# A change to a kernel

A Trainium2 kernel in raw Bass. Each change is traced through the code before it is run; then its result is given, and at the end why.

## The inputs

From the reference program:

~~~python
kernel_name = 'mk_decoder_postln_d1_seqx_r8_881c36'
~~~

The reference program's inputs, by name, type and shape:

~~~text
x: float32 [64, 128, 128]
ctx_768: float32 [64, 120, 96]
mask_BxS2_bf1: bool [64, 120]
L0_attn_Wq: float32 [128, 128]
L0_attn_Wk: float32 [128, 128]
L0_attn_Wv: float32 [128, 128]
L0_xattn_g_norm: float32 [128]
L0_xattn_null_kv: float32 [2, 64]
L0_xattn_Wq: float32 [128, 1024]
L0_xattn_Wkv: float32 [96, 2048]
L0_xattn_Wout: float32 [1024, 128]
L0_xattn_g_out: float32 [128]
L0_ffn_Wg: float32 [8, 128]
L0_ffn_W1: float32 [8, 128, 512]
L0_ffn_W2: float32 [8, 256, 128]
~~~

## The kernel

This version passes the check below. Parts that the changes do not touch are left out, as marked.

~~~python
from contextlib import ExitStack
import concourse.bass as bass
from concourse import mybir
F32 = mybir.dt.float32
F32R = mybir.dt.float32r
BF16 = mybir.dt.bfloat16
I32 = mybir.dt.int32
U8 = mybir.dt.uint8
ALU = mybir.AluOpType
ACT = mybir.ActivationFunctionType
AX_X = mybir.AxisListType.X
B, T, D = 64, 128, 128
S2, C = 120, 96
H, E = 16, 64
KEYS = S2 + 1
CA = C + 2
NULL_ROW, MASK_ROW = C, C + 1
GB = 4
NG = B // GB
HH = H // 2
HB = HH // 2
X, K2, FI = 8, 2, 256
TOKENS = B * T
CAP = int(TOKENS * K2 * 1.25 / X)
SLOTS = X * CAP
# ... lines 26 to 35 stand in the diff
    def enter(self, i, start, per):
        self.loop = (i, start, per, self.n)
    def leave(self, turns):
        i, start, per, n0 = self.loop
        assert self.n - n0 == per, (self.n - n0, per)
        self.n, self.loop = n0 + per * turns, None
    def link(self, ins):
        ins.then_inc(self.sem, 1)
        self.n += 1
        if self.loop is None:
            self.eng.wait_ge(self.sem, self.n)
        else:
            i, start, per, _ = self.loop
            self.eng.wait_ge(self.sem, i * per + (self.n - start * per))
# ... lines 50 to 52 left out
def decoder(nc, x, ctx_in, mask, wq_s, wk_s, wv_s, g_norm, null_kv, wq_c, wkv, wout, g_out, wg, w1, w2, out):
    with ExitStack() as stack:
        def sb(name, shape, dt=F32):
            return stack.enter_context(nc.sbuf_tensor(name, shape, dt))
        def pair(name):
# ... lines 58 to 65 stand in the diff
        ident = sb("ident", [128, 128])
        causal = sb("causal", [T, T])
        before = sb("before", [128, 128], BF16)
# ... lines 69 to 75 stand in the diff
        G_hi, G_lo = sb("G_hi", [D, H, CA], F32R), sb("G_lo", [D, H, CA], F32R)
        wv_aug = sb("wv_aug", [CA, H * E])
        wv_hi, wv_lo = sb("wv_hi", [CA, H * E], F32R), sb("wv_lo", [CA, H * E], F32R)
        wout_sb = sb("wout_sb", [128, H * E // 128, D])
# ... lines 80 to 85 left out
        w1_all = sb("w1_all", [D, X, 2 * FI])
        w2_all = sb("w2_all", [128, X, FI // 128, D])
# ... lines 88 to 95 left out
        r1 = sb("r1", [T, GB, D])
        st6 = sb("st6", [T, GB, 6])
        mv1 = sb("mv1", [T, GB, 2])
        rs1, rn1 = sb("rs1", [T, GB]), sb("rn1", [T, 2, GB])
        lnt = sb("lnt", [T, 3, GB])
# ... lines 101 to 106 left out
        A = sb("A", [128, H, GB, T])
# ... lines 108 to 110 left out
        P = [sb(f"P{i}", [T, H, KEYS]) for i in range(2)]
        PT = sb("PT", [KEYS, HH, T])
        total = [sb(f"total{i}", [T, HH]) for i in range(2)]
        rec = [sb(f"rec{i}", [T, HH]) for i in range(2)]
        OT = sb("OT", [128, 8, T])
# ... lines 116 to 122 stand in the diff
        eq, L2 = sb("eq", [T, GB, X]), sb("L2", [T, GB, X])
        r12 = sb("r12", [T, 2, GB])
        oh = sb("oh", [T, 2, GB, X])
        picked = sb("picked", [T, GB, X], BF16)
        dlt, ex, gate = sb("dlt", [T, GB]), sb("ex", [T, GB]), sb("gate", [T, 2, GB])
        pos, taken = sb("pos", [T, GB, X]), sb("taken", [T, X])
        at = sb("at", [T, 2, GB, X])
# ... lines 130 to 140 stand in the diff
                       sS_masked r1_done r1_var x1_done x2_done mask_col picked_done rank_read slots_done dlt_done r2_var
                       probs_done probs_normed v_kept PT_kept a_kept OT_kept
                       xT_kept sA_kept sV_kept sP_done sPT_kept x1T_kept ctxT_kept x2T_kept logits_kept ex_done
                       out_rstd x1_rstd x2_rstd x1_saved x1T_split ctxT_split scatters_sent
                       dve_chain pool_chain act_chain waited""".split():
# ... lines 146 to 154 left out
            wqT, wkT = eb("wqT", [128, 8, D]), eb("wkT", [128, 8, CA])
        xgT_hi, xgT_lo = sb("xgT_hi", [D, SG], F32R), sb("xgT_lo", [D, SG], F32R)
# ... lines 157 to 177 stand in the diff
                return True, True, True
            c = GB * g + k
# ... lines 180 to 182 left out
        def routes(g):
            return not isinstance(g, int) or 1 <= g <= NG
# ... lines 185 to 188 left out
        def all_groups(eng, group, chain=None, links=0):
# ... lines 190 to 195 left out
            if chain:
                chain.leave(NG - 3)
            group(NG - 1)
# ... lines 199 to 204 stand in the diff
        def _(sp):
            sp.dma_start(x_raw[:], x[0:GB].rearrange("b t d -> t b d")).then_inc(s["x_in"], 16)
            for dst, src in ((wq_a[:], wq_s), (wk_a[:], wk_s), (wv_self[:], wv_s)):
                sp.dma_start(dst, src).then_inc(s["self_in"], 16)
            sp.dma_start(wg_sb[:], wg).then_inc(s["self_in"], 16)
            for dst, src in ((wq_sb[:], wq_c), (wk_aug[0:C, :], wkv[:, 0:H * E])):
                sp.dma_start(dst, src).then_inc(s["cross_in"], 16)
            sp.dma_start(mask_u8[:], mask).then_inc(s["mask_in"], 16)
            sp.wait_ge(s["zero_set"], 1)
            sp.dma_start(ctx_rows[0:S2, :, 0:C], ctx_in[0:GB].rearrange("b j c -> j b c")).then_inc(s["ctx_in"], 16)
            for dst, kv in ((wk_aug, 0), (wv_aug, 1)):
                sp.dma_start(dst[NULL_ROW:NULL_ROW + 1, :].rearrange("o (h e) -> o h e", h=H),
                             null_kv[kv:kv + 1, :].unsqueeze(1).broadcast_to([1, H, E])).then_inc(s["small_in"], 16)
            sp.dma_start(g_col[:], g_norm.rearrange("(d o) -> d o", o=1)).then_inc(s["small_in"], 16)
# ... lines 219 to 227 stand in the diff
            sp.dma_start(x_raw[:], x[GB:2 * GB].rearrange("b t d -> t b d")).then_inc(s["x_in"], 16)
            def group(g):
                def batches(dram, i):
                    part = dram[i * GB:(i + 1) * GB] if isinstance(i, int) else dram[bass.ds(i * GB, GB)]
                    return part.rearrange("b j c -> j b c")
                if more(g):
                    sp.wait_ge(s["ctxT_done"], g + 1)
                    sp.dma_start(ctx_rows[0:S2, :, 0:C], batches(ctx_in, g + 1)).then_inc(s["ctx_in"], 16)
                if routes(g):
# ... lines 237 to 243 stand in the diff
            group(0)
            group(1)
            with sp.Fori(2, NG - 2) as g:
                group(g)
            group(NG - 2)
# ... lines 249 to 273 stand in the diff
            out_rows = out.rearrange("b t d -> (b t) d")
            def token_pair(i):
                for u in range(2):
                    t = 2 * i + u
# ... lines 278 to 283 stand in the diff
                token_pair(i)
            for t in (NG - 2, NG - 1):
                sp.wait_ge(s["out_ready"], t + 1)
# ... lines 287 to 293 stand in the diff
            chain.link(pool.memset(ident[:], 0.0))
            pool.affine_select(out=ident[:], in_=ident[:], pattern=[[-1, 128]], compare_op=ALU.not_equal,
                               fill=1.0, base=0, channel_multiplier=1).then_inc(s["ident_set"], 1)
            pool.wait_ge(s["ident_set"], 1)
# ... lines 298 to 300 left out
            null_mark = ctx_rows[:, :, NULL_ROW:NULL_ROW + 1]
            chain.link(pool.affine_select(out=null_mark, in_=null_mark, pattern=[[0, GB], [0, 1]], compare_op=ALU.not_equal,
# ... lines 303 to 308 stand in the diff
            for t in (before, ones_b):
                chain.link(pool.memset(t[:], 1.0))
# ... lines 311 to 319 left out
            def rsqrt(dst, var, plus):
                alone(pool)
                chain.link(pool.tensor_scalar(plus, var, EPS, None, ALU.add))
                return pool.tensor_tensor(dst, plus, neg_half[:, 0:dst.shape[1]], ALU.pow)
            def self_norm(g):
# ... lines 325 to 329 left out
                rsqrt(rn1[:, 1, :], lnt[:, 2, :], lnt[:, 0, :]).then_inc(s["x1_rstd"], 1)
            def split(hi, lo, whole, done):
                alone(pool)
                chain.link(pool.tensor_copy(hi, whole))
# ... lines 334 to 340 stand in the diff
                part = P[par][:, HH * half:HH * (half + 1), :]
                pool.tensor_tensor(part, part, rec[half][:].unsqueeze(2).broadcast_to([T, HH, KEYS]),
                                   ALU.mult).then_inc(s["probs_normed"], 1)
            def scatter(b):
# ... lines 345 to 351 stand in the diff
                    c, p, q = live(g, k)
# ... lines 353 to 355 left out
                    if q:
                        pool.wait_ge(s["out_var"], GB * g + (k - 1))
                        rsqrt(rs_o[:], mv_o[:, 1:2], lne_o[:]).then_inc(s["out_rstd"], 1)
# ... lines 359 to 365 left out
                    if k == 1 and routes(g):
                        pool.wait_ge(s["r2_var"], g)
                        rsqrt(rs2[:], mv2[:, :, 1], lne2[:]).then_inc(s["x2_rstd"], 1)
                    if k == 1 and (not isinstance(g, int) or g < NG):
                        if routes(g):
                            pool.wait_ge(s["r2_done"], GB * g)
                        alone(pool)
# ... lines 373 to 427 stand in the diff
                return nc.scalar.activation(dst, src, ACT.Copy, **kw)
            def self_xT(g):
                act.wait_ge(s["xT_done"], g + 1)
                copy(xT[:].rearrange("p b t -> p (b t)"), ps_w[:, F, :]).then_inc(s["xT_kept"], 1)
            def self_AV(g):
                act.wait_ge(s["sA_done"], g + 1)
                copy(sA[:].rearrange("p b t -> p (b t)"), ps_w[:, F, :]).then_inc(s["sA_kept"], 1)
                act.wait_ge(s["sV_done"], g + 1)
                copy(sV[:].rearrange("p b t -> p (b t)"), ps_w[:, W, :]).then_inc(s["sV_kept"], 1)
# ... lines 437 to 451 left out
            def keep_A(g, heads):
                for h in heads:
                    act.wait_ge(s["a_done"], g * H + (h + 1))
                    nc.scalar.activation(A[:CA, h].rearrange("p b t -> p (b t)"), ps_w[:CA, bank_of(h), :], ACT.Identity,
                                         bias=row_bias[:, 0:1]).then_inc(s["a_kept"], 1)
# ... lines 457 to 472 left out
            def exp_half(cnt, k, half):
                act.wait_ge(s["shifted_done"], cnt + (half + 1))
                nc.scalar.activation(P[k % 2][:, HH * half:HH * (half + 1), :].rearrange("p h j -> p (h j)"),
                                     shifted[half][:].rearrange("p b h j -> p (b h j)"), ACT.Exp,
                                     scale=(rn1[:, 0, k:k + 1])).then_inc(s["probs_done"], 1)
# ... lines 478 to 534 left out
            all_groups(act, group)
# ... lines 536 to 541 stand in the diff
                    act.wait_ge(s["inp_done"], t + 1)
                    if not isinstance(t, int) or t >= 1:
                        act.wait_ge(s["hid_done"], t)
# ... lines 545 to 569 stand in the diff
            chain.link(v.tensor_copy(mask_f[:], mask_u8[:]))
            v.tensor_scalar(mask_f[:], mask_f[:], 1.0, -MASKED, ALU.subtract, ALU.mult).then_inc(s["setup_mask"], 1)
            dve.wait_ge(s["setup_T"], 4)
            chain.link(v.tensor_copy(maskT[:], ps_s[:S2, 1, 128:128 + B]))
# ... lines 574 to 580 stand in the diff
                chain.link(v.tensor_tensor(sS[:], ps_w[:, F, :].rearrange("p (b t) -> p b t", b=GB),
                                           causal[:].unsqueeze(1).broadcast_to([T, GB, T]), ALU.add))
                v.tensor_reduce(s_nmax[:], sS[:], AX_X, ALU.max, negate=True).then_inc(s["sS_masked"], 1)
            def self_residual(g):
                dve.wait_ge(s["sPV_done"], g + 1)
                dve.wait_ge(s["x_in"], g * 16 + 16)
# ... lines 587 to 614 left out
            dve.wait_ge(s["consts"], 1)
            self_mask(0)
            dve.wait_ge(s["small_in"], 16 * 5)
            for half in range(2):
                dve.wait_ge(s["setup_G"], half + 1)
                ps = ps_v if half == 0 else ps_t
                flat = shifted[0][:].rearrange("p b h j -> p (b h j)")[:, 0:HH * CA]
                whole = flat.rearrange("p (i b c) -> p b i c", b=2, c=CA)
                chain.link(v.tensor_scalar(whole, heads4(ps, D, CA), g_col[:, 0:1], float(E) ** -0.5, ALU.mult, ALU.mult))
# ... lines 624 to 638 stand in the diff
                chain.link(v.tensor_reduce(top[:], scores, AX_X, ALU.max))
                if p:
                    dve.wait_ge(s["probs_done"], cnt + (half - 1))
                v.tensor_tensor(shifted[half][:], scores, top[:].unsqueeze(3).broadcast_to([T, 2, HB, KEYS]),
                                ALU.subtract).then_inc(s["shifted_done"], 1)
            def sum_probs(m, par, half):
                dve.wait_ge(s["probs_done"], m)
                part = P[par][:, HH * half:HH * (half + 1), :]
# ... lines 647 to 649 left out
            def route_top2(g):
                dve.wait_ge(s["logits_kept"], g)
                revs = rev[:].unsqueeze(1).broadcast_to([T, GB, X])
                for j in range(2):
                    src = logits[:] if j == 0 else L2[:]
# ... lines 655 to 663 left out
            def route_ranks(g):
# ... lines 665 to 667 left out
                v.tensor_tensor(taken[:], taken[:], ranks[:, GB, :], ALU.add).then_inc(s["rank_read"], 1)
            def route_slots(g):
# ... lines 670 to 673 left out
                chain.link(v.reciprocal(gate[:, 0, :], gate[:, 0, :]))
                chain.link(v.tensor_reduce(place[:], at[:], AX_X, ALU.add))
                chain.link(v.tensor_tensor(gate[:, 1, :], ex[:], gate[:, 0, :], ALU.mult))
# ... lines 677 to 688 stand in the diff
                    cnt = 2 * GB * g + 2 * k
# ... lines 690 to 755 left out
            all_groups(dve, group, chain, DVE_LINKS)
            route_ranks(NG)
            route_slots(NG)
# ... lines 759 to 764 stand in the diff
                    dve.wait_ge(s["gates_done"], t + 1)
                    dve.wait_ge(s["gelu_done"], t + 1)
# ... lines 767 to 822 stand in the diff
            def turn(dst, src):
                rows = src.shape[0]
                return nc.tensor.transpose(dst, src, ident[:rows, :rows])
# ... lines 826 to 829 left out
            def self_xT(g):
                pe.wait_ge(s["x_in"], g * 16 + 16)
# ... lines 832 to 887 left out
            pe.wait_ge(s["cross_in"], 16 * 2)
            for j in range(8):
                last = turn(ps_v[:, j // 4, 128 * (j % 4):128 * (j % 4 + 1)], wq_sb[:, 128 * j:128 * (j + 1)])
            last.then_inc(s["setup_T"], 1)
            pe.wait_ge(s["small_in"], 16 * 5)
            for j in range(8):
                last = turn(ps_t[:, j // 4, CA * (j % 4):CA * (j % 4 + 1)], wk_aug[:, 128 * j:128 * (j + 1)])
            last.then_inc(s["setup_T"], 1)
# ... lines 896 to 901 stand in the diff
                for i in range(HB):
# ... lines 903 to 906 left out
                last.then_inc(s["setup_G"], 1)
# ... lines 908 to 930 left out
            def group(g):
                for k in range(GB):
                    c, p, q = live(g, k)
                    cnt = 2 * GB * g + 2 * k
                    done = GB * g + k
# ... lines 936 to 1025 left out
                    if k == 3 and more(g):
                        project(g + 1, range(10, H))
                        pe.wait_ge(s["a_kept"], g * H + (H + 15))
                    if k == 3 and routes(g):
# ... lines 1030 to 1033 left out
                        for b in range(GB + 1):
                            for a in range(min(b + 1, GB)):
# ... lines 1036 to 1050 stand in the diff
                pe.wait_ge(s["xg_lo_kept"], t + 1)
                if not isinstance(t, int) or t >= 1:
                    pe.wait_ge(s["hid_done"], t)
                for b in range(4):
# ... lines 1055 to 1057 left out
                    if b == 1:
                        last.then_inc(s["inp_done"], 1)
                last.then_inc(s["gates_done"], 1)
# ... lines 1061 to 1071 stand in the diff
                for u in range(2 * GPX):
                    t = 2 * GPX * i + u
                    if u % GPX == 0:
# ... lines 1075 to 1081 stand in the diff
            expert_pair(0)
            with pe.Fori(1, X // 2 - 1) as i:
# ... lines 1084 to 1091 stand in the diff
def kernel(**inputs):
    import numpy as _np
# ... lines 1094 to 1106 left out
~~~

## The check

Each version is built for the chip and then run in the instruction-level simulator with its race detector on. The run must end, and the outputs must be finite and agree with the reference within bounds. A version can fail by a data race, a semaphore race, a deadlock, NaN or inf, wrong values, a read of memory that it has not written, or a refusal by the build. The simulator fills memory that was never written with NaN and refuses most reads of bytes that still belong to an earlier tile.

## Change 1, to the kernel above

~~~diff
--- before.py
+++ after.py
@@ -26,10 +26,13 @@
 SG = 512
 GPX = CAP // SG
 MASKED = -float(2 ** 100)
-SKIP = float(2 * SLOTS)
+SKIP = 2 * SLOTS
 EPS = 1e-5
 BANK = 512
-assert CAP % SG == 0 and GPX % 2 == 1
+DW = D + 2
+FILL_ROWS = 1024
+RING = GPX
+assert CAP % SG == 0 and GPX % 2 == 1 and SKIP > TOKENS * K2
 class Chain:
     def __init__(self, eng, sem):
         self.eng, self.sem, self.n, self.loop = eng, sem, 0, None
@@ -58,8 +61,8 @@
             return stack.enter_context(nc.psum_tensor(name, [128, 2, BANK], F32))
         def sem(name):
             return stack.enter_context(nc.semaphore(name))
-        xs_d = nc.dram_tensor("routed_rows", [SLOTS, D], F32, kind="Internal").ap()
-        ys_d = nc.dram_tensor("expert_rows", [SLOTS, D], F32, kind="Internal").ap()
+        xs_d = nc.dram_tensor("routed_rows", [SLOTS, DW], F32, kind="Internal").ap()
+        ys_d = nc.dram_tensor("result_rows", [TOKENS * K2, D], F32, kind="Internal").ap()
         x2_d = nc.dram_tensor("tokens_x2", [TOKENS, D], F32, kind="Internal").ap()
         ps_s, ps_t, ps_v, ps_w = pair("ps_scores"), pair("ps_turned"), pair("ps_values"), pair("ps_work")
         W, F = 0, 1
@@ -69,7 +72,8 @@
         ones_b = sb("ones_b", [128, 128], BF16)
         rev = sb("rev", [128, X])
         neg_half = sb("neg_half", [128, GB])
-        zeros = sb("zeros", [128, 2048])
+        zeros = sb("zeros", [128, FILL_ROWS * D // 128])
+        unused = sb("unused", [128, FILL_ROWS // 128, DW])
         row_bias = sb("row_bias", [CA, 1])
         wqk = sb("wqk", [D, D])
         wv_self = sb("wv_self", [D, D])
@@ -116,7 +120,8 @@
         st_o, mv_o, rs_o, lne_o = sb("st_o", [T, 6]), sb("mv_o", [T, 2]), sb("rs_o", [T, 1]), sb("lne_o", [T, 1])
         centred = sb("centred", [T, D])
         r2, mv2, rs2, lne2 = sb("r2", [T, GB, D]), sb("mv2", [T, GB, 2]), sb("rs2", [T, GB]), sb("lne2", [T, GB])
-        x2 = sb("x2", [T, GB, D])
+        routed = sb("routed", [T, 2, GB, DW])
+        x2 = routed[:, 0, :, 0:D]
         x2T = sb("x2T", [D, GB, T])
         logits = sb("logits", [T, GB, X])
         m12 = sb("m12", [T, 2, GB])
@@ -130,11 +135,10 @@
         place, first, over = sb("place", [T, 2, GB]), sb("first", [T, 2, GB]), sb("over", [T, 2, GB])
         slot_f = sb("slot_f", [T, 2, GB])
         slot = sb("slot", [T, 2, GB], I32)
-        back_all = sb("back_all", [T, NG, 2 * GB])
-        gate_all = sb("gate_all", [T, NG, 2 * GB])
+        result_row = sb("result_row", [T, 2, GB])
         s = {}
-        for name in """self_in cross_in small_in wout_in ffn_in mask_in ident_set zero_set consts setup_T setup_Ts setup_qk setup_G setup_Gs setup_mask setup_done
-                       x_in ctx_in xs_zeroed x2_saved scattered
+        for name in """self_in cross_in small_in wout_in ffn_in mask_in ident_set unused_set rows_set token_no zero_set consts setup_T setup_Ts setup_qk setup_G setup_Gs setup_mask setup_done wv_split
+                       x_in ctx_in xs_filled ys_filled x2_saved scattered
                        scores_done v_done PT_done a_done pv_done wout_done
                        xT_done sA_done sV_done sS_done sPT_done sPV_done x1T_done ctxT_done x2T_done logits_done rank_done
                        shifted_done totals_done out_centred out_var r2_done
@@ -157,21 +161,27 @@
         w1_hi = [sb(f"w1_hi{i}", [D, 2 * FI], F32R) for i in range(2)]
         w1_lo = [sb(f"w1_lo{i}", [D, 2 * FI], F32R) for i in range(2)]
         w2_e = [sb(f"w2_e{i}", [128, 2, D]) for i in range(2)]
-        act_u = A[:, 0:2].rearrange("p h b t -> p h (b t)")
-        hid = [A[:, 2 + 2 * i:4 + 2 * i].rearrange("p h b t -> p h (b t)") for i in range(2)]
-        yg = [A[:, 6 + i] for i in range(2)]
-        xg = [A[:, 8 + i] for i in range(2)]
-        for name in """xg_in0 xg_in1 xgT_done xg_hi_kept xg_lo_kept inp_done gates_done gelu_done hid_done y_done y_kept yg_out0 yg_out1 w_split
-                       x2_back0 x2_back1 y_back0 y_back1 idx_set r3_summed r3_var r3_rstd out_ready out_saved0 out_saved1 gathers_sent""".split():
+        flat_A = A[:].rearrange("p h b t -> p (h b t)")
+        place_A = [0]
+        def in_A(*shape):
+            at, size = place_A[0], shape[0] * shape[1]
+            place_A[0] = at + size
+            assert place_A[0] <= H * GB * T
+            return flat_A[:, at:at + size].rearrange("p (r n) -> p r n", n=shape[1])
+        act_u = in_A(2, SG)
+        hid = [in_A(2, SG) for _ in range(2)]
+        yg = [in_A(4, D) for _ in range(2)]
+        xg = [in_A(4, DW) for _ in range(RING)]
+        for name in """xg_in0 xg_in1 xg_in2 xg_in3 xg_in4 w1_hi_kept xgT_done xg_hi_kept xg_lo_kept inp_done gates_done gelu_done hid_done y_done y_kept yg_out0 yg_out1 w_split
+                       x2_back0 x2_back1 y_back0 y_back1 r3_summed r3_var r3_rstd out_ready out_saved0 out_saved1""".split():
             s[name] = sem(name)
-        idx = [sb(f"idx{i}", [T, 2 * GB], I32) for i in range(2)]
         flat_P = [P[i][:].rearrange("p h j -> p (h j)") for i in range(2)]
-        yb = [flat_P[i][:, 0:2 * GB * D].rearrange("p (j b d) -> p j b d", j=2, b=GB) for i in range(2)]
+        yb = [flat_P[i][:, 0:2 * GB * D].rearrange("p (b j d) -> p b j d", j=2, b=GB) for i in range(2)]
         final = [flat_P[i][:, 2 * GB * D:3 * GB * D].rearrange("p (b d) -> p b d", b=GB) for i in range(2)]
         x2b = [shifted[i][:].rearrange("p b h j -> p (b h j)")[:, 0:GB * D].rearrange("p (b d) -> p b d", b=GB) for i in range(2)]
-        r3 = sb("r3", [T, GB, D])
-        gate_t = sb("gate_t", [T, 2 * GB])
-        mv3, rs3, lne3 = sb("mv3", [T, GB, 2]), sb("rs3", [T, GB]), sb("lne3", [T, GB])
+        r3 = [r1, r2]
+        mv3 = [mv1, mv2]
+        rs3, lne3, nb3 = [rs1, rs2], lnt[:, 0, :], [sb(f"nb3_{i}", [T, GB]) for i in range(2)]
         block = stack.enter_context(nc.Block())
         def live(g, k):
             if not isinstance(g, int):
@@ -199,6 +209,8 @@
             group(NG)
         def alone(eng):
             eng.sem_inc(s["waited"], 1)
+        def scatter_count(t, par):
+            return t * 32 + (64 - 32 * par)
         def heads4(ps, rows, width):
             return ps[:rows, :, 0:HB * width].rearrange("p b (h e) -> p b h e", h=HB)
         @block.sync
@@ -219,9 +231,11 @@
             sp.dma_start(g_out_bc[:], g_out.rearrange("(o d) -> o d", o=1).broadcast_to([T, D])).then_inc(s["small_in"], 16)
             sp.dma_start(wv_aug[0:C, :], wkv[:, H * E:2 * H * E]).then_inc(s["small_in"], 16)
             sp.dma_start(wout_sb[:], wout.rearrange("(j p) d -> p j d", p=128)).then_inc(s["wout_in"], 16)
-            rows = 2048 * 128 // D
-            for z in range(SLOTS // rows):
-                sp.dma_start(xs_d[z * rows:(z + 1) * rows].rearrange("(p r) d -> p (r d)", p=128), zeros[:]).then_inc(s["xs_zeroed"], 16)
+            sp.wait_ge(s["unused_set"], 1)
+            for dram, rows, src, done in ((xs_d, SLOTS, unused[:].rearrange("p r d -> p (r d)"), "xs_filled"),
+                                          (ys_d, TOKENS * K2, zeros[:], "ys_filled")):
+                for z in range(0, rows, FILL_ROWS):
+                    sp.dma_start(dram[z:z + FILL_ROWS].rearrange("(p r) d -> p (r d)", p=128), src).then_inc(s[done], 16)
             sp.dma_start(w1_all[:], w1.rearrange("e d f -> d e f")).then_inc(s["ffn_in"], 16)
             sp.dma_start(w2_all[:], w2.rearrange("e (i p) d -> p e i d", p=128)).then_inc(s["ffn_in"], 16)
             sp.wait_ge(s["r1_done"], 1)
@@ -237,7 +251,7 @@
                     sp.wait_ge(s["x2_done"], g)
                     at_row = (g - 1) * (GB * T)
                     rows2 = x2_d[at_row:at_row + GB * T] if isinstance(g, int) else x2_d[bass.ds(at_row, GB * T)]
-                    sp.dma_start(rows2.rearrange("(b t) d -> t b d", t=T), x2[:]).then_inc(s["x2_saved"], 16)
+                    sp.dma_start(rows2.rearrange("(b t) d -> t b d", t=T), x2).then_inc(s["x2_saved"], 16)
                 if not isinstance(g, int) or g + 2 < NG:
                     sp.wait_ge(s["r1_done"], g + 2)
                     sp.dma_start(x_raw[:], batches(x, g + 2)).then_inc(s["x_in"], 16)
@@ -249,25 +263,26 @@
             group(NG - 1)
             group(NG)
             sp.wait_ge(s["scattered"], 16 * 2 * GB * NG)
+            sp.wait_ge(s["xs_filled"], 16 * SLOTS // FILL_ROWS)
             def rows_of(dram, t):
                 part = dram[t * SG:(t + 1) * SG] if isinstance(t, int) else dram[bass.ds(t * SG, SG)]
                 return part.rearrange("(p r) d -> p r d", p=128)
             def expert_pair(i):
                 for u in range(2 * GPX):
                     t = 2 * GPX * i + u
-                    if not isinstance(t, int) or t >= 2:
-                        sp.wait_ge(s["xgT_done"], t - 1)
-                    sp.dma_start(xg[u % 2], rows_of(xs_d, t)).then_inc(s[f"xg_in{u % 2}"], 16)
-                    if not isinstance(t, int) or t >= 2:
-                        sp.wait_ge(s["y_kept"], t - 1)
-                        sp.dma_start(rows_of(ys_d, t - 2), yg[u % 2]).then_inc(s[f"yg_out{u % 2}"], 16)
+                    if not isinstance(t, int) or t >= RING:
+                        sp.wait_ge(s[f"yg_out{(u + 1) % 2}"], scatter_count(t - RING, (u + 1) % 2))
+                    sp.dma_start(xg[u % RING], rows_of(xs_d, t)).then_inc(s[f"xg_in{u % RING}"], 16)
             expert_pair(0)
             with sp.Fori(1, X // 2) as i:
                 expert_pair(i)
-            for t in (X * GPX - 2, X * GPX - 1):
-                sp.wait_ge(s["y_kept"], t + 1)
-                sp.dma_start(rows_of(ys_d, t), yg[t % 2]).then_inc(s[f"yg_out{t % 2}"], 16)
             sp.wait_ge(s["x2_saved"], 16 * NG)
+            for u in range(2):
+                sp.wait_ge(s[f"yg_out{u}"], 64 * X * GPX // 2)
+            def results_of(t):
+                rows = K2 * GB * T
+                part = ys_d[t * rows:(t + 1) * rows] if isinstance(t, int) else ys_d[bass.ds(t * rows, rows)]
+                return part.rearrange("(b t j) d -> t b j d", t=T, j=K2)
             def tokens_of(dram, t):
                 part = dram[t * GB * T:(t + 1) * GB * T] if isinstance(t, int) else dram[bass.ds(t * (GB * T), GB * T)]
                 return part.rearrange("(b t) d -> t b d", t=T)
@@ -278,6 +293,7 @@
                     if not isinstance(t, int) or t >= 2:
                         sp.wait_ge(s["out_ready"], t - 1)
                         sp.dma_start(tokens_of(out_rows, t - 2), final[u]).then_inc(s[f"out_saved{u}"], 16)
+                    sp.dma_start(yb[u], results_of(t)).then_inc(s[f"y_back{u}"], 16)
                     sp.dma_start(x2b[u], tokens_of(x2_d, t)).then_inc(s[f"x2_back{u}"], 16)
             token_pair(0)
             with sp.Fori(1, NG // 2) as i:
@@ -287,7 +303,6 @@
                 sp.dma_start(tokens_of(out_rows, t), final[t % 2]).then_inc(s[f"out_saved{t % 2}"], 16)
             for u in range(2):
                 sp.wait_ge(s[f"out_saved{u}"], 16 * NG // 2)
-                sp.wait_ge(s[f"yg_out{u}"], 16 * X * GPX // 2)
         @block.gpsimd
         def _(pool):
             chain = Chain(pool, s["pool_chain"])
@@ -303,6 +318,7 @@
                                           fill=1.0, base=-S2, channel_multiplier=1))
             chain.link(pool.memset(zeros[:], 0.0))
             chain.link(pool.memset(neg_half[:], -0.5))
+            chain.link(pool.memset(unused[:], 0.0))
             pool.memset(taken[:], 0.0).then_inc(s["zero_set"], 1)
             for t in (causal, row_bias):
                 chain.link(pool.memset(t[:], 0.0))
@@ -334,7 +350,9 @@
                 alone(pool)
                 pool.tensor_tensor(lo, whole, hi.bitcast(F32), ALU.subtract).then_inc(done, 1)
             self_norm(0)
-            pool.wait_ge(s["xs_zeroed"], 16 * (SLOTS // 2048))
+            pool.wait_ge(s["small_in"], 16 * 5)
+            split(wv_hi[:], wv_lo[:], wv_aug[:], s["wv_split"])
+            pool.wait_ge(s["xs_filled"], 16 * SLOTS // FILL_ROWS)
             def norm_probs(m, par, half):
                 pool.wait_ge(s["totals_done"], m)
                 alone(pool)
@@ -345,7 +363,7 @@
                 for j in range(2):
                     pool.indirect_dma_start(
                         out=xs_d, out_offset=bass.IndirectOffsetOnAxis(ap=slot[:, j, b:b + 1], axis=0),
-                        in_=x2[:, b, :], in_offset=None, bounds_check=SLOTS - 1,
+                        in_=routed[:, j, b, :], in_offset=None, bounds_check=SLOTS - 1,
                         oob_is_err=False).then_inc(s["scattered"], 16)
             def group(g):
                 for k in range(GB):
@@ -373,55 +391,43 @@
                         pool.tensor_copy(x1_late[:], x1[:, 1:GB, :]).then_inc(s["x1_saved"], 1)
                     if k == 2 and more(g):
                         self_norm(g + 1)
+                    if k == 3 and routes(g):
+                        pool.wait_ge(s["x2_done"], g)
+                        alone(pool)
+                        chain.link(pool.tensor_copy(routed[:, 1, :, 0:D], x2))
             all_groups(pool, group, chain, POOL_LINKS)
             pool.wait_ge(s["slots_done"], NG)
             for b in range(GB):
                 scatter(b)
+            pool.wait_ge(s["ys_filled"], 16 * TOKENS * K2 // FILL_ROWS)
             def expert_pair(i):
-                for u in range(2):
-                    e = 2 * i + u
-                    if isinstance(e, int) and e == 0:
-                        pool.wait_ge(s["ffn_in"], 16 * 2)
-                    if not isinstance(e, int) or e >= 2:
-                        pool.wait_ge(s["y_done"], GPX * e - GPX)
-                    one = (lambda t: t[:, e]) if isinstance(e, int) else (lambda t: t[:, bass.ds(e, 1)])
-                    whole = one(w1_all) if isinstance(e, int) else one(w1_all).rearrange("p o f -> p (o f)")
-                    down = one(w2_all) if isinstance(e, int) else one(w2_all).rearrange("p o i d -> p (o i) d")
+                for u in range(2 * GPX):
+                    t = 2 * GPX * i + u
+                    pool.wait_ge(s["y_kept"], t + 1)
                     alone(pool)
-                    chain.link(pool.tensor_copy(w2_e[u][:], down))
-                    split(w1_hi[u][:], w1_lo[u][:], whole, s["w_split"])
+                    for r in range(4):
+                        pool.indirect_dma_start(
+                            out=ys_d, out_offset=bass.IndirectOffsetOnAxis(ap=xg[u % RING][:, r, D:D + 1].bitcast(I32), axis=0),
+                            in_=yg[u % 2][:, r, :], in_offset=None, bounds_check=TOKENS * K2 - 1,
+                            oob_is_err=False).then_inc(s[f"yg_out{u % 2}"], 16)
             expert_pair(0)
             with pool.Fori(1, X // 2) as i:
-                chain.enter(i, 1, 4)
                 expert_pair(i)
-            chain.leave(X // 2 - 1)
-            for u in range(2):
-                pool.wait_ge(s[f"yg_out{u}"], 16 * X * GPX // 2)
-            def gather(t, u):
-                pool.wait_ge(s["idx_set"], t + 1)
-                if not isinstance(t, int) or t >= 2:
-                    pool.wait_ge(s["r3_summed"], t - 1)
-                alone(pool)
-                for b in range(GB):
-                    for j in range(2):
-                        pool.indirect_dma_start(
-                            out=yb[u][:, j, b, :], out_offset=None, in_=ys_d,
-                            in_offset=bass.IndirectOffsetOnAxis(ap=idx[u][:, j * GB + b:j * GB + b + 1], axis=0),
-                            ).then_inc(s[f"y_back{u}"], 16)
             def token_pair(i):
                 for u in range(2):
                     t = 2 * i + u
-                    if not (isinstance(t, int) and t + 1 == NG):
-                        gather(t + 1, (u + 1) % 2)
                     pool.wait_ge(s["r3_var"], t + 1)
-                    rsqrt(rs3[:], mv3[:, :, 1], lne3[:]).then_inc(s["r3_rstd"], 1)
-            gather(0, 0)
+                    if not isinstance(t, int) or t >= 2:
+                        pool.wait_ge(s["out_ready"], t - 1)
+                    chain.link(rsqrt(rs3[u][:], mv3[u][:, :, 1], lne3))
+                    chain.link(pool.tensor_tensor(nb3[u][:], mv3[u][:, :, 0], rs3[u][:], ALU.mult))
+                    alone(pool)
+                    pool.tensor_scalar(nb3[u][:], nb3[u][:], -1.0, None, ALU.mult).then_inc(s["r3_rstd"], 1)
             token_pair(0)
-            with pool.Fori(1, NG // 2 - 1) as i:
-                chain.enter(i, 1, 2)
+            with pool.Fori(1, NG // 2) as i:
+                chain.enter(i, 1, 6)
                 token_pair(i)
-            chain.leave(NG // 2 - 2)
-            token_pair(NG // 2 - 1)
+            chain.leave(NG // 2 - 1)
         @block.scalar
         def _(act):
             def copy(dst, src, **kw):
@@ -536,6 +542,10 @@
             def rows_hi(t):
                 act.wait_ge(s["xgT_done"], t + 1)
                 copy(xgT_hi[:], ps_t[:, 0, :]).then_inc(s["xg_hi_kept"], 1)
+            def weights_hi(e, par):
+                one = slice(e, e + 1) if isinstance(e, int) else bass.ds(e, 1)
+                copy(w2_e[par][:], w2_all[:, one].rearrange("p o i d -> p (o i) d"))
+                copy(w1_hi[par][:], w1_all[:, one].rearrange("p o f -> p (o f)")).then_inc(s["w1_hi_kept"], 1)
             def expert_pair(i):
                 for u in range(2 * GPX):
                     t = 2 * GPX * i + u
@@ -545,25 +555,36 @@
                     nc.scalar.activation(act_u, ps_v[:], ACT.Gelu).then_inc(s["gelu_done"], 1)
                     if not (isinstance(t, int) and t + 1 == X * GPX):
                         rows_hi(t + 1)
-                    if not isinstance(t, int) or t >= 1:
-                        keep_y(t - 1, (u - 1) % 2)
-            def keep_y(t, par):
-                act.wait_ge(s["y_done"], t + 1)
-                if not isinstance(t, int) or t >= 2:
-                    act.wait_ge(s[f"yg_out{par}"], store_count(t - 2, par))
-                copy(yg[par].rearrange("p r d -> p (r d)"), ps_s[:, 0, :]).then_inc(s["y_kept"], 1)
-            def store_count(t, par):
-                return t * 8 + (16 - 8 * par)
+                    e = 2 * i + (u // GPX + 1)
+                    if u % GPX == 1 and not (isinstance(e, int) and e == X):
+                        weights_hi(e, (u // GPX + 1) % 2)
+            act.wait_ge(s["ffn_in"], 16 * 2)
+            weights_hi(0, 0)
             rows_hi(0)
             expert_pair(0)
             with act.Fori(1, X // 2 - 1) as i:
                 expert_pair(i)
             expert_pair(X // 2 - 1)
-            keep_y(X * GPX - 1, 1)
+            def token_pair(i):
+                for u in range(2):
+                    t = 2 * i + u
+                    act.wait_ge(s["r3_rstd"], t + 1)
+                    if not isinstance(t, int) or t >= 2:
+                        act.wait_ge(s[f"out_saved{u}"], (t - 2) * 8 + (16 - 8 * u))
+                    for b in range(GB):
+                        last = nc.scalar.activation(final[u][:, b, :], r3[u][:, b, :], ACT.Identity,
+                                                    scale=rs3[u][:, b:b + 1], bias=nb3[u][:, b:b + 1])
+                    last.then_inc(s["out_ready"], 1)
+            token_pair(0)
+            with act.Fori(1, NG // 2) as i:
+                token_pair(i)
         @block.vector
         def _(dve):
             chain = Chain(dve, s["dve_chain"])
             v = nc.vector
+            dve.wait_ge(s["zero_set"], 1)
+            v.tensor_scalar(unused[:, :, D:D + 1].bitcast(I32), unused[:, :, D:D + 1], 1.0, float(SKIP), ALU.mult,
+                            ALU.add).then_inc(s["unused_set"], 1)
             dve.wait_ge(s["setup_qk"], 1)
             v.tensor_scalar(wqk[:], ps_s[:, 1, 0:D], float(D) ** -0.5, None, ALU.mult).then_inc(s["setup_done"], 1)
             dve.wait_ge(s["mask_in"], 16)
@@ -574,7 +595,6 @@
             def mask_col(g):
                 src = maskT[:, GB * g:GB * (g + 1)] if isinstance(g, int) else maskT[:, bass.ds(g * GB, GB)]
                 v.tensor_scalar(ctx_rows[0:S2, :, MASK_ROW], src, 1.0, None, ALU.mult).then_inc(s["mask_col"], 1)
-            dve.wait_ge(s["zero_set"], 1)
             mask_col(0)
             def self_mask(g):
                 dve.wait_ge(s["sS_done"], g + 1)
@@ -624,15 +644,23 @@
                 hi = G_hi[:, HH * half:HH * (half + 1), :].rearrange("p h c -> p (h c)")
                 lo = G_lo[:, HH * half:HH * (half + 1), :].rearrange("p h c -> p (h c)")
                 chain.link(v.tensor_copy(hi, flat))
-                chain.link(v.tensor_tensor(lo, flat, hi.bitcast(F32), ALU.subtract))
+                last = v.tensor_tensor(lo, flat, hi.bitcast(F32), ALU.subtract)
                 if half == 0:
+                    chain.link(last)
                     self_residual(0)
                     self_stats(0)
                     self_apply(0)
                     x1T_rest(0)
+                else:
+                    last.then_inc(s["setup_Gs"], 1)
             split_ctxT(0)
-            chain.link(v.tensor_copy(wv_hi[:], wv_aug[:]))
-            v.tensor_tensor(wv_lo[:], wv_aug[:], wv_hi[:].bitcast(F32), ALU.subtract).then_inc(s["setup_Gs"], 1)
+            dve.wait_ge(s["token_no"], 1)
+            for b in range(GB):
+                for j in range(2):
+                    last = v.tensor_scalar(result_row[:, j, b:b + 1], ps_s[:, 1, 0:1], float(K2), float(K2 * T * b + j),
+                                           ALU.mult, ALU.add)
+            last.then_inc(s["rows_set"], 1)
+            dve.wait_ge(s["rows_set"], 1)
             def shift(c, cnt, half, p):
                 dve.wait_ge(s["scores_done"], cnt + (half + 1))
                 scores = heads4(ps_s, T, KEYS)
@@ -677,12 +705,11 @@
                 v.tensor_scalar(first[:], r12[:], -float(CAP), float(X * CAP), ALU.mult, ALU.add)
                 chain.link(v.tensor_scalar(over[:], place[:], float(CAP), None, ALU.is_ge))
                 chain.link(v.tensor_tensor(slot_f[:], first[:], place[:], ALU.add))
-                v.scalar_tensor_tensor(slot[:], over[:], SKIP, slot_f[:], ALU.mult, ALU.add).then_inc(s["slots_done"], 1)
-                dst = (lambda t: t[:, g - 1, :].rearrange("p (j b) -> p j b", j=2)) if isinstance(g, int) else \
-                    (lambda t: t[:, bass.ds(g - 1, 1), :].rearrange("p o (j b) -> p (o j) b", j=2))
-                chain.link(v.scalar_tensor_tensor(dst(back_all), place[:], float(CAP - 1), first[:], ALU.min, ALU.add))
-                chain.link(v.tensor_scalar(over[:], over[:], -1.0, 1.0, ALU.mult, ALU.add))
-                chain.link(v.tensor_tensor(dst(gate_all), over[:], gate[:], ALU.mult))
+                v.tensor_scalar(routed[:, :, :, D + 1], gate[:], 1.0, None, ALU.mult)
+                v.tensor_scalar(routed[:, :, :, D].bitcast(I32), result_row[:], 1.0, None, ALU.mult)
+                v.scalar_tensor_tensor(slot[:], over[:], float(SKIP), slot_f[:], ALU.mult, ALU.add).then_inc(s["slots_done"], 1)
+                dve.wait_ge(s["slots_done"], g)
+                chain.link(v.tensor_scalar(result_row[:], result_row[:], float(K2 * GB * T), None, ALU.add))
             def group(g):
                 for k in range(GB):
                     c, p, q = live(g, k)
@@ -759,6 +786,18 @@
             def rows_lo(t):
                 dve.wait_ge(s["xg_hi_kept"], t + 1)
                 v.tensor_tensor(xgT_lo[:], ps_t[:, 0, :], xgT_hi[:].bitcast(F32), ALU.subtract).then_inc(s["xg_lo_kept"], 1)
+            def weights_lo(e, par):
+                dve.wait_ge(s["w1_hi_kept"], e + 1)
+                alone(dve)
+                one = slice(e, e + 1) if isinstance(e, int) else bass.ds(e, 1)
+                v.tensor_tensor(w1_lo[par][:], w1_all[:, one].rearrange("p o f -> p (o f)"), w1_hi[par][:].bitcast(F32),
+                                ALU.subtract).then_inc(s["w_split"], 1)
+            def keep_y(t, u):
+                dve.wait_ge(s["y_done"], t + 1)
+                if not isinstance(t, int) or t >= 2:
+                    dve.wait_ge(s[f"yg_out{u % 2}"], scatter_count(t - 2, u % 2))
+                v.tensor_tensor(yg[u % 2], ps_s[:, u % 2, :].rearrange("p (r d) -> p r d", r=4),
+                                xg[u % RING][:, :, D + 1:D + 2].broadcast_to([128, 4, D]), ALU.mult).then_inc(s["y_kept"], 1)
             def expert_pair(i):
                 for u in range(2 * GPX):
                     t = 2 * GPX * i + u
@@ -767,56 +806,40 @@
                     v.tensor_tensor(hid[u % 2], act_u, ps_w[:], ALU.mult).then_inc(s["hid_done"], 1)
                     if not (isinstance(t, int) and t + 1 == X * GPX):
                         rows_lo(t + 1)
+                    e = 2 * i + (u // GPX + 1)
+                    if u % GPX == 1 and not (isinstance(e, int) and e == X):
+                        weights_lo(e, (u // GPX + 1) % 2)
+                    if not isinstance(t, int) or t >= 1:
+                        keep_y(t - 1, (u - 1) % (2 * GPX))
+            weights_lo(0, 0)
             rows_lo(0)
             expert_pair(0)
             with dve.Fori(1, X // 2 - 1) as i:
                 expert_pair(i)
             expert_pair(X // 2 - 1)
-            def set_idx(t, u):
-                src = (lambda a: a[:, t, :]) if isinstance(t, int) else (lambda a: a[:, bass.ds(t, 1), :].rearrange("p o n -> p (o n)"))
-                if not isinstance(t, int) or t >= 2:
-                    dve.wait_ge(s[f"y_back{u}"], back_count(t - 2, u))
-                v.tensor_scalar(idx[u][:], src(back_all), 1.0, None, ALU.mult).then_inc(s["idx_set"], 1)
-            def back_count(t, u):
-                return t * (8 * GB * 2) + (16 * 2 * GB - 8 * GB * 2 * u)
-            set_idx(0, 0)
+            keep_y(X * GPX - 1, 2 * GPX - 1)
             def token_pair(i):
                 for u in range(2):
                     t = 2 * i + u
-                    if not (isinstance(t, int) and t + 1 >= NG):
-                        set_idx(t + 1, (u + 1) % 2)
-                    gates = gate_all[:, t, :] if isinstance(t, int) else gate_all[:, bass.ds(t, 1), :].rearrange("p o n -> p (o n)")
-                    chain.link(v.tensor_scalar(gate_t[:], gates, 1.0, None, ALU.mult))
-                    dve.wait_ge(s[f"y_back{u}"], back_count(t, u))
+                    dve.wait_ge(s[f"y_back{u}"], t * 8 + (16 - 8 * u))
                     dve.wait_ge(s[f"x2_back{u}"], t * 8 + (16 - 8 * u))
-                    for j in range(2):
-                        for b in range(GB):
-                            last = v.scalar_tensor_tensor(r3[:, b, :], yb[u][:, j, b, :], gate_t[:, j * GB + b:j * GB + b + 1],
-                                                          (x2b[u] if j == 0 else r3)[:, b, :], ALU.mult, ALU.add)
-                        if j == 0:
-                            chain.link(last)
-                    last.then_inc(s["r3_summed"], 1)
+                    if not isinstance(t, int) or t >= 2:
+                        dve.wait_ge(s["out_ready"], t - 1)
+                    chain.link(v.tensor_tensor(r3[u][:], x2b[u], yb[u][:, :, 0, :], ALU.add))
+                    v.tensor_tensor(r3[u][:], r3[u][:], yb[u][:, :, 1, :], ALU.add).then_inc(s["r3_summed"], 1)
                     dve.wait_ge(s["r3_summed"], t + 1)
                     for b in range(GB):
-                        last = v.bn_stats(st6[:, b, :], r3[:, b, :])
+                        last = v.bn_stats(st6[:, b, :], r3[u][:, b, :])
                     chain.link(last)
                     alone(dve)
                     for b in range(GB):
-                        last = v.bn_aggr(mv3[:, b, :], st6[:, b, :])
+                        last = v.bn_aggr(mv3[u][:, b, :], st6[:, b, :])
                     last.then_inc(s["r3_var"], 1)
-                    dve.wait_ge(s["r3_rstd"], t + 1)
-                    if not isinstance(t, int) or t >= 2:
-                        dve.wait_ge(s[f"out_saved{u}"], (t - 2) * 8 + (16 - 8 * u))
-                    for b in range(GB):
-                        last = v.tensor_scalar(final[u][:, b, :], r3[:, b, :], mv3[:, b, 0:1], rs3[:, b:b + 1],
-                                               ALU.subtract, ALU.mult)
-                    last.then_inc(s["out_ready"], 1)
             token_pair(0)
-            with dve.Fori(1, NG // 2 - 1) as i:
-                chain.enter(i, 1, 6)
+            with dve.Fori(1, NG // 2) as i:
+                chain.enter(i, 1, 4)
                 token_pair(i)
-            chain.leave(NG // 2 - 2)
-            token_pair(NG // 2 - 1)
+            chain.leave(NG // 2 - 1)
         @block.tensor
         def _(pe):
             mm = nc.tensor.matmul
@@ -896,6 +919,8 @@
             self_S(0)
             pe.wait_ge(s["setup_mask"], 1)
             turn(ps_s[:S2, 1, 128:128 + B], mask_f[:]).then_inc(s["setup_T"], 1)
+            pe.wait_ge(s["consts"], 1)
+            mm(ps_s[:, 1, 0:1], before[:], ones_b[:, 0:1], start=True, stop=True).then_inc(s["token_no"], 1)
             pe.wait_ge(s["setup_Ts"], 3)
             for half in range(2):
                 ps = ps_v if half == 0 else ps_t
@@ -1036,15 +1061,19 @@
                                 last = mm(ranks[:, X * b:X * (b + 1)], (before if a == b else ones_b)[:], picked[:, a, :],
                                           start=(a == 0), stop=(a == min(b, GB - 1)))
                         last.then_inc(s["rank_done"], 1)
-            pe.wait_ge(s["consts"], 1)
+            pe.wait_ge(s["wv_split"], 1)
+            pe.wait_ge(s["rows_set"], 1)
             pe.wait_ge(s["wout_in"], 16)
             all_groups(pe, group)
-            def turn_rows(t, u):
-                pe.wait_ge(s[f"xg_in{u % 2}"], t * 8 + (16 - 8 * (u % 2)))
+            def load_count(i, u):
+                return i * (16 * 2) + 16 * (u // RING + 1)
+            def turn_rows(i, u):
+                t = 2 * GPX * i + u
+                pe.wait_ge(s[f"xg_in{u % RING}"], load_count(i, u))
                 if not isinstance(t, int) or t >= 1:
                     pe.wait_ge(s["xg_lo_kept"], t)
                 for r in range(4):
-                    last = turn(ps_t[:, 0, 128 * r:128 * (r + 1)], xg[u % 2][:, r, :])
+                    last = turn(ps_t[:, 0, 128 * r:128 * (r + 1)], xg[u % RING][:, r, 0:D])
                 last.then_inc(s["xgT_done"], 1)
             def up(t, u):
                 e = u // GPX
@@ -1061,11 +1090,11 @@
             def down(t, u):
                 e = u // GPX
                 pe.wait_ge(s["hid_done"], t + 1)
-                if not isinstance(t, int) or t >= 1:
-                    pe.wait_ge(s["y_kept"], t)
+                if not isinstance(t, int) or t >= 2:
+                    pe.wait_ge(s["y_kept"], t - 1)
                 for r in range(4):
                     for j in range(2):
-                        last = mm(ps_s[:, 0, D * r:D * (r + 1)], hid[u % 2][:, j, 128 * r:128 * (r + 1)], w2_e[e][:, j, :],
+                        last = mm(ps_s[:, u % 2, D * r:D * (r + 1)], hid[u % 2][:, j, 128 * r:128 * (r + 1)], w2_e[e][:, j, :],
                                   start=(j == 0), stop=(j == 1))
                 last.then_inc(s["y_done"], 1)
             def expert_pair(i):
@@ -1075,7 +1104,7 @@
                         pe.wait_ge(s["w_split"], 2 * i + (u // GPX + 1))
                     up(t, u)
                     if not (isinstance(t, int) and t + 1 == X * GPX):
-                        turn_rows(t + 1, (u + 1) % (2 * GPX))
+                        turn_rows(i + (u + 1) // (2 * GPX), (u + 1) % (2 * GPX))
                     if not isinstance(t, int) or t >= 1:
                         down(t - 1, (u - 1) % (2 * GPX))
             turn_rows(0, 0)
@@ -1084,8 +1113,8 @@
                 expert_pair(i)
             expert_pair(X // 2 - 1)
             down(X * GPX - 1, 2 * GPX - 1)
-POOL_LINKS = 10
-DVE_LINKS = 53
+POOL_LINKS = 11
+DVE_LINKS = 51
 _INS = ["x", "ctx_768", "mask_BxS2_bf1", "L0_attn_Wq", "L0_attn_Wk", "L0_attn_Wv", "L0_xattn_g_norm",
         "L0_xattn_null_kv", "L0_xattn_Wq", "L0_xattn_Wkv", "L0_xattn_Wout", "L0_xattn_g_out",
         "L0_ffn_Wg", "L0_ffn_W1", "L0_ffn_W2"]
~~~

### Trace

1. Hunks in order.
 - Constants: `SKIP` becomes an integer; `DW`=130, `FILL_ROWS`=1024, `RING`=GPX.
 - DRAM: `xs_d` widens to DW; `ys_d` becomes [TOKENS*K2, D].
 - SBUF: `zeros` shrinks, `unused` is new, `x2` becomes a view of `routed`; `back_all`, `gate_all`, `idx`, `gate_t` and the private `r3` go; `result_row` and `nb3` are new.
 - Semaphores: `unused_set rows_set token_no wv_split xs_filled ys_filled xg_in2..4 w1_hi_kept` are new.
 - A carve-up: `in_A` places `act_u`, `hid`, `yg`, `xg`.
 - SP: two fills, ring loads, plain `yb` loads.
 - Pool: `wv` split, a copy into `routed[:, 1]`, result scatters, `nb3`.
 - ACT: `weights_hi`, final normalisation.
 - DVE: the int mark in `unused`, `result_row`, the `routed` columns, `weights_lo`, `keep_y`, sums.
 - PE: `token_no` matmul into `ps_s` bank 1, ring counts, alternating y banks.
 - Link constants 11 and 51.

2. Sizes. CAP = 8192·2·1.25/8 = 2560, SLOTS = 20480, GPX = 5, NG = 16, SKIP = 40960 > 16384. `in_A`: 1024 + 2·1024 + 2·512 + 5·520 = 6696 ≤ 8192, so the assert holds. Per partition, `zeros` falls 4096 bytes, `unused` adds 4160, `routed` adds 2112 over `x2`, and the removed `r3`, `back_all` and `gate_all` return 3072. The sum of these sizes does not grow.

3. Fills. Does every byte of `unused` have a writer? Pool's `memset(unused[:], 0.0)` is linked before the `zero_set` increment, DVE waits for `zero_set`, computes 0·1+40960 into the int32 view and raises `unused_set`; SP waits for it. SP makes 20 fills of `xs_d` (320 = 16·20480//1024) and 16 of `ys_d` (256). Pool waits for 320 before its groups and for 256 before result scatters. DVE's first wait needs only Pool's setup, so no cycle arises.

4. `wv_hi` split. Pool waits `small_in` ≥ 80: two null rows, `g_col`, `g_out_bc`, `wv_aug`, five loads. PE waits `wv_split` before `all_groups`. `setup_Gs` still gets one increment, now on the second half's `lo`, after both halves of G.

5. `token_no`. `mm(ps_s[:, 1, 0:1], before[:], ones_b[:, 0:1])` sums `before` over its contraction rows. The same matrix gives earlier-token counts in the ranks, so row t receives t. `result_row` = 2t + 256b + j, then +1024 per group. `results_of` reads "(b t j) d", row 2(128b+t)+j: equal. PE waits `rows_set` before scores reuse `ps_s`.

6. Same instruction, bank question. PE has just done `turn(ps_s[:S2, 1, 128:128 + B], mask_f[:])` with a `setup_T` increment; DVE answers with `tensor_copy(maskT[:], ps_s[:S2, 1, 128:128 + B])`. PE then needs only `consts`, a Pool signal, before writing column 0 of bank 1. No printed line orders that write against DVE's read. Bytes are disjoint, columns 0 against 128..191, so the values are safe. The Trainium skill's PSUM page says a TensorE write and a VectorE read of one bank and quadrant at the same time collide. In time, the matmul is one bf16 column directly behind the transpose, while DVE must first see the semaphore raised by that transpose; overlap is narrow. Whether Pool's left-out setup adds an order is not visible. This stays an open risk.

7. Routing. DVE writes the gate and int columns of `routed`, then `slot` with `slots_done`; Pool waits for it before scattering. The `result_row` update waits for `slots_done` ≥ g, so its reader has finished. Links: three removed, one added, 53 → 51. Reuse of `routed` against the previous scatters depends on DVE's wait before writing `x2`, in left-out lines; both j scatters read `x2` before, and route_slots(g) follows logits made from the new `x2`.

8. Pool copy. At k=3 Pool waits `x2_done` ≥ g and links `tensor_copy(routed[:, 1, :, 0:D], x2)`. DVE may write columns D and D+1 then, which are disjoint bytes. Scatters of that group are issued later by Pool itself. Its `x2_rstd` duty sits at k=1, before this wait. One added link gives 11.

9. Ring. t=0..4 load freely. t=5 (u=5) waits `yg_out0` ≥ scatter_count(0,0) = 64; t=6 waits `yg_out1` ≥ 32+32 = 64; t=39 waits parity 0 for tile 34: 1088+64 = 1152 = 18·64. Could tile t-3's increments fill tile t-5's count? `keep_y(t)` waits for scatter_count(t-2), so the later four DMAs are not issued until the earlier four have landed. Loads: `load_count(i,u)` = 32i+16(u//5+1); t=17 gives i=1, u=7, 64, the fourth load of slot 2. Correct. The slot's gate and index columns are read by DVE and Pool before tile t's scatters complete.

10. y banks. down(t) writes bank t%2 and waits `y_kept` ≥ t-1, meaning tile t-2 was read. `keep_y` has one PSUM input and writes SBUF. At t=39 the trailing `keep_y(39, 9)` uses bank 1 and xg[4]; both match.

11. Weights. At t=10i+1 ACT overwrites parity 1, last used by expert 2i-1. ACT has passed `inp_done` ≥ t+1, and PE issued down(10i-1) before up(10i+1); the TensorE page says matmuls complete in program order. At t=10i+6 the same argument covers down(10i+4). DVE's low part waits `w1_hi_kept` ≥ e+1, and PE waits `w_split` with the expert's count, which also covers the `w2_e` copy. e=8 is skipped. No cycle: ACT reaches `weights_hi` after `rows_hi(t+1)`, whose transposes need `xg_lo_kept` ≥ t+1, already given.

12. Tail. SP waits 64·20 = 1280 per parity, matching 20 tiles of four scatters. DVE writes `r3[u]` and `mv3[u]` after `out_ready` ≥ t-1; Pool waits the same before `rs3`/`nb3`; ACT waits `out_saved` (t=2: 16, t=3: 16). `st6` reuse is separated by the linked sum. Pool's chain has 3 links per token tile, 6 per turn, 7 turns; DVE has 2 per tile, 4 per turn. `nb3` = -mean·rstd with `Identity` gives (x-mean)·rstd.

13. Values. Overflowed pairs take slots above SLOTS-1 and are skipped; their result rows stay zero. Unused slots hold zero data, gate 0 and row 40960, beyond the bound, so nothing is written for them.

14. Weighing. Counts, rings, aliases and indices agree. The one place no printed line closes is the `token_no` matmul beside the `maskT` read in bank 1, a race if the detector orders by bank instead of by bytes or actual overlap. The riskiest ring access, the reload of `xg`, is closed by `scatter_count(t - RING, (u + 1) % 2)`. The forecast is a pass, with a data race as the main alternative.

Verdict before the run: it passes the check (chance of passing: 66 in 100).

### Result

The version failed with a data race.

~~~text
PsumBankConflict: PSUM bank conflict (core 0): DVE READ(ps_scores) and the earlier PE WRITE(ps_scores) both use PSUM bank 1, partitions 0-31, and nothing orders them: the earlier instruction is PE instruction #35 and engine DVE is only synchronized with PE instructions through #34.
Prior Instruction I-3766 :  PE Matmult wait:S[consts]>=1 out=[dt.float32@ps_scores_set+512:[[1024, 128], [1, 1]]] in=[dt.bfloat16@ones_b_set:[[128, 128], [1, 1]], dt.bfloat16@before_set:[[128, 128], [1, 128]]] start_tensor_calc=True stop_tensor_calc=True tile_size=(128, 128) tile_position=(0, 0)  update:S[token_no]++1
Current Instruction I-2125 : DVE TensorCopy wait:S[setup_T]>=4 out=[dt.float32@maskT_set:[[64, 120], [1, 64]]] in=[dt.float32@ps_scores_set+640:[[1024, 120], [1, 64]]]  update:S[dve_chain]++1
~~~

## Trying a fix

Step 6 found this: I-3766, PE #35, is the `token_no` matmul, and I-2125 is DVE's `maskT` copy; DVE knows PE only through #34. The matmul must wait for that copy; `mask_col`, raised after the copy's link, supplies the order.

~~~diff
--- before.py
+++ after.py
@@ -921,4 +921,5 @@
             turn(ps_s[:S2, 1, 128:128 + B], mask_f[:]).then_inc(s["setup_T"], 1)
             pe.wait_ge(s["consts"], 1)
+            pe.wait_ge(s["mask_col"], 1)
             mm(ps_s[:, 1, 0:1], before[:], ones_b[:, 0:1], start=True, stop=True).then_inc(s["token_no"], 1)
             pe.wait_ge(s["setup_Ts"], 3)
~~~

`chain.link` makes DVE wait for the `maskT` copy before `mask_col(0)` raises `mask_col`, so PE writes bank 1 only afterwards. DVE's printed waits up to there need the fourth `setup_T`, which PE has already issued, so no cycle should arise. No link count or space changes. The main risk is a second fault that this early one hid: a bank conflict after `token_no` in left-out PE lines, or an unlinked copy in the expert stage. Chance of passing: 72 in 100.

The patched version passed the check.

The run confirms that waiting for `mask_col` removes the reported conflict and that no second fault follows in the simulator; the patched version was not run on a chip. The patch cures the fault and keeps the whole change. It orders slightly more than the copy needs: the increment that PE waits for is on the first mask column, which DVE writes after the copy.

## Why change 1 failed

The deciding rule is the bank rule of the Trainium skill's PSUM page: accesses by two engines to one bank and quadrant must be kept apart, disjoint columns included. Before the change, no printed line between the mask transpose and `all_groups(pe, group)` wrote that bank. On a chip, an overlap would raise `PSUM_COLLISION` and could give the reader wrong data; whether the two overlap in time here was not run.

The trace in hindsight. Step 6 named the exact pair and wrote "No printed line orders that write against DVE's read", then left it as "an open risk" because "overlap is narrow". Timing orders nothing. The step's "so the values are safe" is false too: by the page that it cites, a colliding read can return wrong data even at disjoint columns. Step 14 then forecast a pass on the doubt whether the detector orders "by bank", so the gap could have been called.

Step 10 holds under the same rule: `down(t)` writes bank t%2 once tile t-2 was read, and `keep_y(t-1)` may only be reading the other bank. The index `u % 2` gives that parity, since 2·GPX is even.

Step 7 leaves the order of the rewrite of `x2` after the earlier scatters to a wait in left-out lines, as it says itself, so the printed code cannot confirm it. Step 14's "The one place no printed line closes" is therefore too strong. The patched version keeps that code unchanged.

To carry over. When a change adds a TensorE write into a spare column of a PSUM bank, list every read or write of that bank by ScalarE or VectorE in the same 32-partition quadrants, before and after it, and demand an order between each and the new write; disjoint columns and a narrow time window do not order them.
